# A change to a kernel

A Trainium2 kernel in raw Bass. Each change is traced through the code before it is run; then its result is given, and at the end why.

## The inputs

The reference program's inputs, by name, type and shape:

~~~text
dense_ctx: float32 [1024, 16]
ids: int32 [1024, 32]
tbl_0: float32 [1250, 64]
tbl_1: float32 [125000, 64]
tbl_2: float32 [1250, 64]
tbl_3: float32 [12500, 64]
tbl_4: float32 [12500, 64]
tbl_5: float32 [12500, 64]
tbl_6: float32 [1000, 64]
tbl_7: float32 [1250, 64]
tbl_8: float32 [125000, 64]
tbl_9: float32 [125000, 64]
tbl_10: float32 [1250, 64]
tbl_11: float32 [1000, 64]
tbl_12: float32 [1250, 64]
tbl_13: float32 [12500, 64]
tbl_14: float32 [1000, 64]
tbl_15: float32 [1250, 64]
tbl_16: float32 [1250, 64]
tbl_17: float32 [1000, 64]
tbl_18: float32 [12500, 64]
tbl_19: float32 [1000, 64]
tbl_20: float32 [1000, 64]
tbl_21: float32 [12500, 64]
tbl_22: float32 [1250, 64]
tbl_23: float32 [12500, 64]
tbl_24: float32 [1000, 64]
tbl_25: float32 [1250, 64]
tbl_26: float32 [1250, 64]
tbl_27: float32 [1000, 64]
tbl_28: float32 [1250, 64]
tbl_29: float32 [1250, 64]
tbl_30: float32 [1250, 64]
tbl_31: float32 [1250, 64]
W_top1: float32 [208, 512]
b_top1: float32 [512]
W_top2: float32 [512, 256]
b_top2: float32 [256]
W_top3: float32 [256, 1]
L0_rec_W0: float32 [128, 1024]
L0_rec_b0: float32 [128]
L0_rec_W1: float32 [128, 2048]
L0_rec_b1: float32 [128]
~~~

## The kernel

This version passes the check below.

~~~python
from contextlib import ExitStack
import concourse.bass as bass
from concourse import mybir
F32 = mybir.dt.float32
F32R = mybir.dt.float32r
I32 = mybir.dt.int32
ALU = mybir.AluOpType
ACT = mybir.ActivationFunctionType
AX = mybir.AxisListType
P = 128
B = 1024
F = 32
D = 64
O = 128
H = O // 2
DENSE = 16
H1, H2 = 512, 256
BC = B // P
DPC = 4
C = DPC * P
GPB = D // DPC
T = BC * GPB
SHIFTS = F // 2
SLOTS = [("L1", 0), ("L1", 1), ("L0", 0), ("L1", 2), ("L0", 1),
         ("L1", 3), ("L1", 4), ("L1", 5), ("L1", 6), ("L1", 7)]
NS = len(SLOTS)
LAG = 5
LOW_LAG = 2
NZ = 5
PLAIN = 16
LATE = 5
WHO_FIRST = "NVNVVNVNVN"
WHO = "GVGGVGVGVG"
def slots_of(t):
    if isinstance(t, int) and t < 0:
        return [s for s in range(NS) if SLOTS[s][0] == "L0"]
    if isinstance(t, int) and t == T - 1:
        return [s for s in range(NS) if SLOTS[s][0] == "L1"]
    return list(range(NS))
def who(t, s, first):
    return (WHO_FIRST if (t < PLAIN if isinstance(t, int) else first) else WHO)[s]
def count(which, t, s, first):
    if isinstance(t, int):
        return sum(who(u, v, None) in which for u in range(-1, t + 1) for v in slots_of(u) if u < t or v <= s)
    t0 = 0 if first else PLAIN
    each = sum(w in which for w in (WHO_FIRST if first else WHO))
    return t * each + (count(which, t0, s, None) - t0 * each)
def cin_tower(nc, dense, ids, tables, w0, b0, w1, b1, wt1, bt1, wt2, bt2, wt3, out):
    ctx = ExitStack()
    with ctx:
        def sb(name, shape, dt=F32):
            return ctx.enter_context(nc.sbuf_tensor(name, shape, dt))
        def ps(name, shape):
            return ctx.enter_context(nc.psum_tensor(name, shape, F32))
        def sem(name):
            return ctx.enter_context(nc.semaphore(name))
        emb = sb("emb", [P, BC * F, D])
        ids_sb = sb("ids_sb", [P, BC, F], I32)
        stage = sb("stage", [P, DPC, 2, 2, F], F32R)
        xhl = sb("xhl", [P, 2, C], F32R)
        x4 = sb("x4", [P, C])
        sq = sb("sq", [P, C])
        sq_r = sb("sq_r", [P, C], F32R)
        z = sb("z", [P, NZ, 2, C])
        z_hi = sb("z_hi", [P, NZ, 2, C], F32R)
        z_lo = sb("z_lo", [P, NZ, 2, C], F32R)
        hid2 = sb("hid2", [P, 2, C])
        direct = sb("direct", [P, C])
        rel1 = sb("rel1", [P, 2, C])
        acc0 = sb("acc0", [P, BC, C // 2])
        acc1 = sb("acc1", [P, BC, C // 2])
        ident = sb("ident", [P, P])
        ident_r = sb("ident_r", [P, P], F32R)
        sel_r = sb("sel_r", [P, F, H], F32R)
        rot_r = sb("rot_r", [P, SHIFTS, F], F32R)
        rep_r = sb("rep_r", [P, 4, F], F32R)
        w0_t = sb("w0_t", [P, SHIFTS // 4, O])
        w0_hi = sb("w0_hi", [P, SHIFTS // 4, O], F32R)
        w0_lo = sb("w0_lo", [P, SHIFTS // 4, O], F32R)
        w1_hi = sb("w1_hi", [P, F // 2, O], F32R)
        w1_lo = sb("w1_lo", [P, F // 2, O], F32R)
        w0_sq = sb("w0_sq", [P, O])
        w0_sq_r = sb("w0_sq_r", [P, O], F32R)
        w1_t = sb("w1_t", [P, F // 2, O])
        b0_sb = sb("b0_sb", [P, 1])
        b1_sb = sb("b1_sb", [P, 1])
        wt3_sb = sb("wt3_sb", [P, H2 // P])
        bt1_sb = sb("bt1_sb", [P, H1 // P])
        bt2_sb = sb("bt2_sb", [P, H2 // P])
        wt1a = sb("wt1a", [P, H1])
        scr = z[:, :, :, :].rearrange("p a b c -> p (a b c)")
        w0_sb, w0_sym = scr[:, 0:F * F], scr[:, F * F:2 * F * F]
        w0_pair = scr[:, 2 * F * F:2 * F * F + SHIFTS * F].rearrange("p (s i) -> p s i", i=F)
        w0_diag = scr[:, 3 * F * F:3 * F * F + P].rearrange("p (r i) -> p r i", i=F)
        fold = scr[:, 4 * F * F:4 * F * F + 2 * F]
        w1_sb = acc1[:, :, :].rearrange("p a b -> p (a b)")
        w1_mh = acc0[:, :, :].rearrange("p a b -> p (a b)")
        top = emb[:, :, :].rearrange("p a d -> p (a d)")
        feat_a, feat_b = top[:, 0:B], top[:, B:2 * B]
        h1_sb = top[:, 2 * B:2 * B + 4 * B].rearrange("p (k b) -> p k b", b=B)
        h2_sb = top[:, 6 * B:8 * B].rearrange("p (k b) -> p k b", b=B)
        y_sb = top[0:1, 8 * B:9 * B]
        off = LATE * F * D
        wt1b = top[:, off:off + H1]
        off += H1
        wt2_sb = top[:, off:off + H1 // P * H2].rearrange("p (k n) -> p k n", n=H2)
        off += H1 // P * H2
        dense_sb = top[:, off:off + BC * DENSE].rearrange("p (c f) -> p c f", f=DENSE)
        pair = [ps(f"pair{i}", [P, 2, C]) for i in range(2)]
        p_out1 = ps("p_out1", [P, 2, C])
        p_out0 = ps("p_out0", [P, C])
        p_x = ps("p_x", [P, C])
        ids_loaded = sem("ids_loaded")
        w_loaded = sem("w_loaded")
        top_loaded = sem("top_loaded")
        gathered = [sem(f"gathered{i}") for i in range(BC)]
        emb_ready = sem("emb_ready")
        pool_made = sem("pool_made")
        ident_ready = sem("ident_ready")
        consts_ready = sem("consts_ready")
        w0_added = sem("w0_added")
        w0_folded = sem("w0_folded")
        w_turned = sem("w_turned")
        w_copied = sem("w_copied")
        acc_cleared = sem("acc_cleared")
        hi_staged = sem("hi_staged")
        w_split = sem("w_split")
        sq_ready = sem("sq_ready")
        zh_ready = sem("zh_ready")
        zl_vector = sem("zl_vector")
        zl_pool = sem("zl_pool")
        staged = sem("staged")
        transposed = sem("transposed")
        xhl_ready = sem("xhl_ready")
        quad_ready = sem("quad_ready")
        x4_ready = sem("x4_ready")
        selected = sem("selected")
        z_ready = sem("z_ready")
        contracted = sem("contracted")
        out0_ready = sem("out0_ready")
        hid_ready = sem("hid_ready")
        direct_ready = sem("direct_ready")
        direct_used = sem("direct_used")
        rel1_ready = sem("rel1_ready")
        rel1_used = sem("rel1_used")
        dense_turned = sem("dense_turned")
        feat_cleared = sem("feat_cleared")
        feat_ready = sem("feat_ready")
        top_mm = sem("top_mm")
        top_act = sem("top_act")
        stored = sem("stored")
        block = ctx.enter_context(nc.Block())
        def steps(eng, step):
            step(0)
            step(1)
            with eng.Fori(1, PLAIN // 2, 1) as i:
                step(2 * i, 0, True)
                step(2 * i + 1, 1, True)
            step(PLAIN)
            step(PLAIN + 1)
            with eng.Fori(PLAIN // 2 + 1, T // 2 - 1, 1) as i:
                step(2 * i, 0, False)
                step(2 * i + 1, 1, False)
            step(T - 2)
            step(T - 1)
        def has(t, k):
            return not isinstance(t, int) or 0 <= t + k < T
        BATCHES = [1, 4, 4, 4, 4, 4]
        TOP_ACTS = 2 * (H1 // P) + 2 * (H2 // P) + 2
        def turned(n):
            return pair[n % 2][:, 0, :]
        TOP_BANKS = [pair[0][:, 0, :], pair[0][:, 1, :], pair[1][:, 0, :], pair[1][:, 1, :]]
        def top_bank(n):
            return TOP_BANKS[n % 4]
        def pos(t, s):
            if isinstance(t, int):
                return count("NVG", t, s, None) - 1
            return t * NS + (pos(0, s))
        def at(t, p, s, n):
            return pos(t, s) % n if isinstance(t, int) else (p * NS + pos(0, s)) % n
        def lagged(t, p, first, n, lag):
            slots = slots_of(t)
            if n >= lag:
                return t, p, first, slots[n - lag]
            if not has(t, -1):
                before = [(-1, 1, None, s) for s in slots_of(-1)]
                k = len(before) - lag + n
                return before[k] if k >= 0 else None
            return t - 1, 1 - p, first, NS - lag + n
        def rest(t, p, lag):
            return [(t, p, None, s) for s in slots_of(t)[-lag:]]
        W_LOADS = 4
        TOP_LOADS = 9
        @block.sync
        def _(sp):
            sp.dma_start(ids_sb[:, :, :], ids.rearrange("(c p) f -> p c f", p=P)).then_inc(ids_loaded, 16)
            sp.dma_start(w0_sb, w0).then_inc(w_loaded, 16)
            sp.dma_start(w1_sb, w1).then_inc(w_loaded, 16)
            sp.dma_start(b0_sb[:, :], b0.rearrange("(p a) -> p a", a=1)).then_inc(w_loaded, 16)
            sp.dma_start(b1_sb[:, :], b1.rearrange("(p a) -> p a", a=1)).then_inc(w_loaded, 16)
            sp.wait_ge(feat_cleared, 1)
            sp.dma_start(wt1a[0:DENSE, :], wt1[O + H:O + H + DENSE, :]).then_inc(top_loaded, 16)
            sp.dma_start(wt1a[H:P, :], wt1[0:H, :]).then_inc(top_loaded, 16)
            sp.dma_start(wt3_sb[:, :], wt3.rearrange("(k p) n -> p (k n)", p=P),
                         allow_slow_non_contiguous=True).then_inc(top_loaded, 16)
            sp.dma_start(bt1_sb[:, :], bt1.rearrange("(k p) -> p k", p=P),
                         allow_slow_non_contiguous=True).then_inc(top_loaded, 16)
            sp.dma_start(bt2_sb[:, :], bt2.rearrange("(k p) -> p k", p=P),
                         allow_slow_non_contiguous=True).then_inc(top_loaded, 16)
            sp.wait_ge(staged, (LATE + 1) * GPB)
            sp.dma_start(wt1b[:, :], wt1[H:H + O, :]).then_inc(top_loaded, 16)
            sp.dma_start(wt2_sb[:, :, :], wt2.rearrange("(k p) n -> p k n", p=P)).then_inc(top_loaded, 16)
            sp.dma_start(dense_sb[:, :, :], dense.rearrange("(c p) f -> p c f", p=P)).then_inc(top_loaded, 16)
            sp.wait_ge(top_act, TOP_ACTS)
            sp.dma_start(out.rearrange("b a -> a b"), y_sb).then_inc(stored, 16)
            sp.wait_ge(stored, 16)
        @block.gpsimd
        def _(pool):
            def gather(c):
                for f in range(F):
                    pool.indirect_dma_start(
                        emb[:, c * F + f, :], None, tables[f],
                        bass.IndirectOffsetOnAxis(ap=ids_sb[:, c, f:f + 1], axis=0),
                    ).then_inc(gathered[c], 16)
            made = [0]
            def after(ins):
                made[0] += 1
                ins.then_inc(pool_made, 1)
                pool.wait_ge(pool_made, made[0])
            pool.wait_ge(ids_loaded, 16)
            gather(0)
            after(pool.memset(ident[:, :], 0.0))
            pool.affine_select(out=ident[:, :], in_=ident[:, :], compare_op=ALU.not_equal, fill=1.0, base=0,
                               pattern=[[-1, P]], channel_multiplier=1).then_inc(ident_ready, 1)
            after(pool.memset(fold[:, :], 0.0))
            for base in range(F, -P, -F):
                after(pool.affine_select(out=fold[:, :], in_=fold[:, :], compare_op=ALU.not_equal, fill=1.0,
                                         base=base, pattern=[[-1, 2 * F]], channel_multiplier=1))
            pool.tensor_copy(fold[:, 0:1], fold[:, 0:1]).then_inc(ident_ready, 1)
            for c in range(BC):
                if c + 1 < BC:
                    gather(c + 1)
                pool.wait_ge(gathered[c], 16 * F)
                pool.sem_inc(emb_ready, 1)
            def low_part(t, p, first, s):
                if who(t, s, first) != "G":
                    return
                pool.wait_ge(zh_ready, count("VG", t, s, first))
                buf = at(t, p, s, NZ)
                pool.tensor_tensor(z_lo[:, buf, :, :], z[:, buf, :, :], z_hi[:, buf, :, :],
                                   ALU.subtract).then_inc(zl_pool, 1)
            def step(t, p=None, first=None):
                p = t % 2 if p is None else p
                for s in slots_of(t):
                    low_part(t, p, first, s)
            step(PLAIN)
            step(PLAIN + 1)
            with pool.Fori(PLAIN // 2 + 1, T // 2 - 1, 1) as i:
                step(2 * i, 0, False)
                step(2 * i + 1, 1, False)
            step(T - 2)
            step(T - 1)
        @block.scalar
        def _(act):
            act.wait_ge(w_loaded, 16 * W_LOADS)
            for n in range(len(BATCHES)):
                act.wait_ge(w_turned, n + 1)
                width = BATCHES[n] * O
                if n == 0:
                    full, high = w0_sq[:, :], w0_sq_r[:, :]
                elif n == 1:
                    full, high = (w[:, :, :].rearrange("p a b -> p (a b)") for w in (w0_t, w0_hi))
                else:
                    full, high = (w[:, 4 * (n - 2):4 * (n - 1), :].rearrange("p a b -> p (a b)")
                                  for w in (w1_t, w1_hi))
                nc.scalar.copy(full, turned(n)[:, 0:width]).then_inc(w_copied, 1)
                nc.scalar.copy(high, turned(n)[:, 0:width]).then_inc(w_copied, 1)
            def stage_high(t):
                act.wait_ge(emb_ready, t // GPB + 1)
                if not isinstance(t, int) or t > 0:
                    act.wait_ge(transposed, t)
                src = emb[:, bass.ds((t // GPB) * F, F), bass.ds((t % GPB) * DPC, DPC)].rearrange("p f d -> p d f")
                nc.scalar.copy(stage[:, :, :, 0, :],
                               src.unsqueeze(2).to_broadcast([P, DPC, 2, F])).then_inc(hi_staged, 1)
            def copy_xhl(t, p):
                act.wait_ge(transposed, t + 1)
                nc.scalar.copy(xhl[:, p, :], p_x[:, :]).then_inc(xhl_ready, 1)
            def copy_x4(t):
                act.wait_ge(quad_ready, t + 1)
                if not isinstance(t, int) or t > 0:
                    act.wait_ge(out0_ready, t)
                nc.scalar.copy(x4[:, :], p_x[:, :]).then_inc(x4_ready, 1)
                nc.scalar.activation(sq[:, :], p_x[:, :], ACT.Square).then_inc(x4_ready, 1)
                act.wait_ge(x4_ready, 3 * t + 2)
                nc.scalar.copy(sq_r[:, :], sq[:, :]).then_inc(x4_ready, 1)
            def relu_out0(t, p):
                act.wait_ge(out0_ready, t + 1)
                if not isinstance(t, int) or t > 1:
                    act.wait_ge(z_ready, pos(t - 2, NS - 1) + 1)
                nc.scalar.activation(hid2[0:H, p, :], p_out0[0:H, :], ACT.Relu,
                                     bias=b0_sb[0:H, :]).then_inc(hid_ready, 1)
                nc.scalar.activation(hid2[H:P, p, :], p_out0[0:H, :], ACT.Relu,
                                     bias=b0_sb[0:H, :]).then_inc(hid_ready, 1)
                if not isinstance(t, int) or t > 0:
                    act.wait_ge(direct_used, 2 * t)
                nc.scalar.activation(direct[H:P, :], p_out0[H:P, :], ACT.Relu,
                                     bias=b0_sb[H:P, :]).then_inc(direct_ready, 1)
            def relu_out1(t, p):
                act.wait_ge(contracted, pos(t, NS - 1) + 1)
                if not isinstance(t, int) or t > 1:
                    act.wait_ge(rel1_used, 2 * (t - 1))
                nc.scalar.activation(rel1[:, p, :], p_out1[:, p, :], ACT.Relu,
                                     bias=b1_sb[:, :]).then_inc(rel1_ready, 1)
            def high_part(t, p, first, s):
                if who(t, s, first) == "N":
                    return
                act.wait_ge(z_ready, pos(t, s) + 1)
                if not isinstance(t, int) or pos(t, s) >= NZ:
                    act.wait_ge(contracted, pos(t, s) + 1 - NZ)
                buf = at(t, p, s, NZ)
                nc.scalar.copy(z_hi[:, buf, :, :], z[:, buf, :, :]).then_inc(zh_ready, 1)
            stage_high(0)
            copy_xhl(0, 0)
            copy_x4(0)
            for s in slots_of(-1):
                high_part(-1, 1, None, s)
            stage_high(1)
            relu_out0(0, 0)
            def step(t, p=None, first=None):
                p = t % 2 if p is None else p
                if has(t, 1):
                    copy_xhl(t + 1, 1 - p)
                for n, s in enumerate(slots_of(t)):
                    high_part(t, p, first, s)
                    if n == 0 and has(t, 1):
                        copy_x4(t + 1)
                    if n == LAG - 1 and has(t, -1):
                        relu_out1(t - 1, 1 - p)
                    if n == 6 and has(t, 2):
                        stage_high(t + 2)
                if has(t, 1):
                    relu_out0(t + 1, 1 - p)
            steps(act, step)
            relu_out1(T - 1, (T - 1) % 2)
            done = 0
            act.wait_ge(top_loaded, 16 * (TOP_LOADS - 1))
            for half in range(2):
                cols = slice(half * C, (half + 1) * C)
                for k in range(H1 // P):
                    done += 1
                    act.wait_ge(top_mm, done)
                    nc.scalar.activation(h1_sb[:, k, cols], top_bank(done - 1), ACT.Relu,
                                         bias=bt1_sb[:, k:k + 1]).then_inc(top_act, 1)
            for half in range(2):
                cols = slice(half * C, (half + 1) * C)
                for k in range(H2 // P):
                    done += 1
                    act.wait_ge(top_mm, done)
                    nc.scalar.activation(h2_sb[:, k, cols], top_bank(done - 1), ACT.Relu,
                                         bias=bt2_sb[:, k:k + 1]).then_inc(top_act, 1)
            for half in range(2):
                done += 1
                act.wait_ge(top_mm, done)
                nc.scalar.copy(y_sb[:, half * C:(half + 1) * C],
                               top_bank(done - 1)[0:1, :]).then_inc(top_act, 1)
        @block.vector
        def _(dve):
            nc.vector.memset(wt1a[:, :], 0.0).then_inc(feat_cleared, 1)
            dve.wait_ge(ident_ready, 2)
            nc.vector.tensor_copy(ident_r[:, :], ident[:, :])
            nc.vector.tensor_copy(sel_r[:, :, :], fold[:, 0:F].unsqueeze(2).to_broadcast([P, F, H]))
            for s in range(SHIFTS):
                nc.vector.tensor_copy(rot_r[:, s, :], fold[:, s + 1:s + 1 + F])
            nc.vector.tensor_copy(rep_r[:, :, :],
                                  fold[:, 0:F].unsqueeze(1).to_broadcast([P, 4, F])).then_inc(consts_ready, 1)
            dve.wait_ge(w_loaded, 16 * W_LOADS)
            v = w0_sb.rearrange("p (i j) -> p i j", j=F)
            nc.vector.tensor_tensor(w0_sym.rearrange("p (i j) -> p i j", j=F), v,
                                    w0_sb.rearrange("p (i j) -> p j i", j=F), ALU.add).then_inc(w0_added, 1)
            nc.vector.tensor_copy(w1_mh.rearrange("p (m h) -> p m h", h=H),
                                  w1_sb.rearrange("p (h m) -> p m h", m=F))
            for r in range(4):
                nc.vector.tensor_scalar(w0_diag[:, r, :], w0_sb[:, 0:F * F:F + 1], 1.0, None, ALU.mult)
            dve.wait_ge(w0_added, 1)
            for s in range(1, SHIFTS + 1):
                scale = 0.5 if s == SHIFTS else 1.0
                split = F - s
                nc.vector.tensor_scalar(w0_pair[:, s - 1, 0:split], w0_sym[:, s:s + (F + 1) * (split - 1) + 1:F + 1],
                                        scale, None, ALU.mult)
                start = (F + 1) * split + s - F
                last = nc.vector.tensor_scalar(w0_pair[:, s - 1, split:F],
                                               w0_sym[:, start:start + (F + 1) * (s - 1) + 1:F + 1],
                                               scale, None, ALU.mult)
            last.then_inc(w0_folded, 1)
            for n in range(len(BATCHES)):
                dve.wait_ge(w_copied, 2 * (n + 1))
                if n == 0:
                    for q in (1, 3):
                        rows = slice(q * F, (q + 1) * F)
                        last = nc.vector.tensor_tensor(w0_sq_r[rows, :], w0_sq[rows, :], w0_sq_r[rows, :],
                                                       ALU.subtract)
                elif n == 1:
                    last = nc.vector.tensor_tensor(w0_lo[:, :, :], w0_t[:, :, :], w0_hi[:, :, :], ALU.subtract)
                else:
                    k = slice(4 * (n - 2), 4 * (n - 1))
                    last = nc.vector.tensor_tensor(w1_lo[:, k, :], w1_t[:, k, :], w1_hi[:, k, :], ALU.subtract)
                last.then_inc(w_split, 1)
            def stage_low(t):
                dve.wait_ge(hi_staged, t + 1)
                src = emb[:, bass.ds((t // GPB) * F, F), bass.ds((t % GPB) * DPC, DPC)].rearrange("p f d -> p d f")
                nc.vector.tensor_tensor(stage[:, :, :, 1, :], src.unsqueeze(2).to_broadcast([P, DPC, 2, F]),
                                        stage[:, :, :, 0, :], ALU.subtract).then_inc(staged, 1)
            def squares_low(t):
                dve.wait_ge(x4_ready, 3 * (t + 1))
                nc.vector.tensor_tensor(sq_r[H:P, :], sq[H:P, :], sq_r[H:P, :], ALU.subtract).then_inc(sq_ready, 1)
            def multiply(t, p, first, s, other):
                g = pos(t, s)
                dve.wait_ge(selected, g + 1)
                if not isinstance(t, int) or g >= NZ:
                    dve.wait_ge(contracted, g + 1 - NZ)
                nc.vector.tensor_tensor(z[:, at(t, p, s, NZ), :, :], pair[at(t, p, s, 2)][:, :, :],
                                        other.unsqueeze(1).to_broadcast([P, 2, C]),
                                        ALU.mult).then_inc(z_ready, 1)
            def low_part(entry):
                if entry is None or who(entry[0], entry[3], entry[2]) != "V":
                    return
                t, p, first, s = entry
                dve.wait_ge(zh_ready, count("VG", t, s, first))
                buf = at(t, p, s, NZ)
                nc.vector.tensor_tensor(z_lo[:, buf, :, :], z[:, buf, :, :], z_hi[:, buf, :, :],
                                        ALU.subtract).then_inc(zl_vector, 1)
            def add_up(t, acc, src, used):
                for half in range(2):
                    if half or not isinstance(t, int) or t > 0:
                        dve.wait_ge(used, 2 * t + half)
                    dst = acc[:, bass.ds(t // GPB, 1), :]
                    nc.vector.tensor_tensor(dst, dst, src[:, half * (C // 2):(half + 1) * (C // 2)].unsqueeze(1),
                                            ALU.add).then_inc(used, 1)
            def add_direct(t):
                dve.wait_ge(direct_ready, t + 1)
                add_up(t, acc0[H:P, :, :], direct[H:P, :], direct_used)
            def add_rel1(t, p):
                dve.wait_ge(rel1_ready, t + 1)
                add_up(t, acc1[:, :, :], rel1[:, p, :], rel1_used)
            stage_low(0)
            squares_low(0)
            for s in slots_of(-1):
                multiply(-1, 1, None, s, x4[:, :])
            for s in slots_of(-1):
                low_part((-1, 1, None, s))
            stage_low(1)
            dve.wait_ge(w_turned, len(BATCHES))
            nc.vector.memset(acc0[:, :, :], 0.0).then_inc(acc_cleared, 1)
            nc.vector.memset(acc1[:, :, :], 0.0).then_inc(acc_cleared, 1)
            dve.wait_ge(acc_cleared, 2)
            def step(t, p=None, first=None):
                p = t % 2 if p is None else p
                for n, s in enumerate(slots_of(t)):
                    kind, k = SLOTS[s]
                    if s == 0:
                        dve.wait_ge(hid_ready, 2 * (t + 1))
                    if (kind, k) == ("L0", 0):
                        dve.wait_ge(x4_ready, 3 * (t + 1) + 1)
                    multiply(t, p, first, s, x4[:, :] if kind == "L0" else hid2[:, p, :])
                    entry = lagged(t, p, first, n, LOW_LAG)
                    if entry is not None and (not isinstance(entry[0], int) or entry[0] >= 0):
                        low_part(entry)
                    if s == 1:
                        add_direct(t)
                    if s == 5 and has(t, 1):
                        squares_low(t + 1)
                    if s == 7 and has(t, 2):
                        stage_low(t + 2)
                    if s == LAG + 1 and has(t, -1):
                        add_rel1(t - 1, 1 - p)
            steps(dve, step)
            for entry in rest(T - 1, (T - 1) % 2, LOW_LAG):
                low_part(entry)
            add_rel1(T - 1, (T - 1) % 2)
            dve.wait_ge(rel1_used, 2 * T)
            dve.wait_ge(direct_used, 2 * T)
            nc.vector.memset(feat_a[:, :], 0.0).then_inc(feat_cleared, 1)
            dve.wait_ge(feat_cleared, 2)
            nc.vector.tensor_reduce(feat_a[H:P, :].rearrange("p (c b) -> p c b", b=P),
                                    acc0[H:P, :, :].rearrange("p c (d b) -> p c b d", b=P),
                                    AX.X, ALU.add).then_inc(feat_ready, 1)
            for half in range(2):
                dve.wait_ge(dense_turned, half + 1)
                nc.vector.tensor_copy(feat_a[0:DENSE, half * C:(half + 1) * C],
                                      p_out0[0:DENSE, :] if half == 0 else p_x[0:DENSE, :]).then_inc(feat_ready, 1)
            nc.vector.tensor_reduce(feat_b[:, :].rearrange("p (c b) -> p c b", b=P),
                                    acc1[:, :, :].rearrange("p c (d b) -> p c b d", b=P),
                                    AX.X, ALU.add).then_inc(feat_ready, 1)
        @block.tensor
        def _(pe):
            pe.wait_ge(ident_ready, 1)
            pe.wait_ge(w0_folded, 1)
            for n, batch in enumerate(BATCHES):
                if n >= 2:
                    pe.wait_ge(w_copied, 2 * (n - 1))
                for a in range(batch):
                    if n == 0:
                        src = w0_diag.rearrange("p r i -> p (r i)")
                    elif n == 1:
                        src = w0_pair[:, 4 * a:4 * a + 4, :].rearrange("p s i -> p (s i)")
                    else:
                        j = 4 * (n - 2) + a
                        src = w1_mh[:, j * P:(j + 1) * P]
                    last = nc.tensor.transpose(turned(n)[:, a * O:(a + 1) * O], src, ident[:, :])
                last.then_inc(w_turned, 1)
            pe.wait_ge(w_copied, 2 * len(BATCHES))
            pe.wait_ge(w_split, len(BATCHES))
            pe.wait_ge(consts_ready, 1)
            def transpose_chunk(t):
                pe.wait_ge(staged, t + 1)
                if not isinstance(t, int) or t > 0:
                    pe.wait_ge(x4_ready, 3 * t)
                for d in range(DPC):
                    last = nc.tensor.matmul(p_x[:, d * P:(d + 1) * P], stage[:, d, :, :, :].rearrange("p c l f -> p (c l f)"), ident_r[:, :],
                                            start=True, stop=True)
                last.then_inc(transposed, 1)
            def quadruple(t, p):
                pe.wait_ge(xhl_ready, t + 1)
                nc.tensor.matmul(p_x[:, :], rep_r[0:2 * F, :, :].rearrange("p r i -> p (r i)"), xhl[0:2 * F, p, :],
                                 start=True, stop=True).then_inc(quad_ready, 1)
            def select(t, p, first, s):
                kind, k = SLOTS[s]
                g = pos(t, s)
                px = p if kind == "L1" else 1 - p
                if not isinstance(t, int) or g >= 2:
                    pe.wait_ge(z_ready, g - 1)
                for a in range(2):
                    rows = slice(a * 2 * F, (a + 1) * 2 * F)
                    j = 2 * k + a
                    pick = (sel_r[rows, 2 * j:2 * j + 2, :] if kind == "L1" else rot_r[rows, 4 * j:4 * j + 4, :]
                            ).rearrange("p a b -> p (a b)")
                    last = nc.tensor.matmul(pair[at(t, p, s, 2)][:, a, :], pick, xhl[rows, px, :],
                                            start=True, stop=True)
                last.then_inc(selected, 1)
            def squares(t):
                pe.wait_ge(sq_ready, t + 1)
                nc.tensor.matmul(p_out0[:, :], w0_sq_r[:, :], sq_r[:, :], start=False,
                                 stop=True).then_inc(out0_ready, 1)
            def contract(entry):
                if entry is None:
                    return
                t, p, first, s = entry
                kind, k = SLOTS[s]
                if (kind, k) == ("L0", 0) and (not isinstance(t, int) or t >= 0):
                    pe.wait_ge(direct_ready, t + 1)
                if (kind, k) == ("L1", 0) and (not isinstance(t, int) or t > 1):
                    pe.wait_ge(rel1_ready, t - 1)
                maker = who(t, s, first)
                if maker == "N":
                    pe.wait_ge(z_ready, pos(t, s) + 1)
                else:
                    pe.wait_ge(zh_ready, count("VG", t, s, first))
                buf = at(t, p, s, NZ)
                full, high, low = (w1_t, w1_hi, w1_lo) if kind == "L1" else (w0_t, w0_hi, w0_lo)
                dst = p_out1[:, p, :] if kind == "L1" else p_out0[:, :]
                tiles = F // 2 if kind == "L1" else SHIFTS // 4
                work = []
                for a in range(2):
                    j = 2 * k + a
                    if maker == "N":
                        work.append((full[:, j, :], z[:, buf, a, :], False))
                    else:
                        work += [(high[:, j, :], z_hi[:, buf, a, :], False), (low[:, j, :], z_hi[:, buf, a, :], False)]
                if maker != "N":
                    work += [(high[:, 2 * k + a, :], z_lo[:, buf, a, :], a == 0) for a in range(2)]
                for i, (w, x, needs_low) in enumerate(work):
                    if needs_low and maker == "V":
                        pe.wait_ge(zl_vector, count("V", t, s, first))
                    if needs_low and maker == "G":
                        pe.wait_ge(zl_pool, count("G", t, s, first))
                    last = nc.tensor.matmul(dst, w, x, start=(k == 0 and i == 0),
                                            stop=(kind == "L1" and 2 * k + 2 == tiles and i == len(work) - 1))
                last.then_inc(contracted, 1)
                if (kind, k) == ("L0", 1):
                    squares(t + 1)
            transpose_chunk(0)
            quadruple(0, 0)
            for s in slots_of(-1):
                select(-1, 1, None, s)
            for s in slots_of(-1):
                contract((-1, 1, None, s))
            def step(t, p=None, first=None):
                p = t % 2 if p is None else p
                if has(t, 1):
                    transpose_chunk(t + 1)
                for n, s in enumerate(slots_of(t)):
                    if n == 1 and has(t, 1):
                        quadruple(t + 1, 1 - p)
                    select(t, p, first, s)
                    entry = lagged(t, p, first, n, LAG)
                    if entry is not None and (not isinstance(entry[0], int) or entry[0] >= 0):
                        contract(entry)
            steps(pe, step)
            for entry in rest(T - 1, (T - 1) % 2, LAG):
                contract(entry)
            pe.wait_ge(top_loaded, 16 * (TOP_LOADS - 1))
            pe.wait_ge(direct_ready, T)
            pe.wait_ge(x4_ready, 3 * T)
            for c in range(BC):
                bank = p_out0 if c < 4 else p_x
                last = nc.tensor.transpose(bank[0:DENSE, (c % 4) * P:(c % 4 + 1) * P], dense_sb[:, c, :], ident[:, :])
                if c % 4 == 3:
                    last.then_inc(dense_turned, 1)
            pe.wait_ge(feat_ready, 4)
            done = 0
            for half in range(2):
                cols = slice(half * C, (half + 1) * C)
                for k in range(H1 // P):
                    if done >= 4:
                        pe.wait_ge(top_act, done - 3)
                    nc.tensor.matmul(top_bank(done), wt1a[:, k * P:(k + 1) * P], feat_a[:, cols], start=True, stop=False)
                    nc.tensor.matmul(top_bank(done), wt1b[:, k * P:(k + 1) * P], feat_b[:, cols], start=False,
                                     stop=True).then_inc(top_mm, 1)
                    done += 1
            for half in range(2):
                cols = slice(half * C, (half + 1) * C)
                for k in range(H2 // P):
                    pe.wait_ge(top_act, max(done - 3, 4 * (half + 1)))
                    for q in range(H1 // P):
                        last = nc.tensor.matmul(top_bank(done), wt2_sb[:, q, k * P:(k + 1) * P], h1_sb[:, q, cols],
                                                start=(q == 0), stop=(q == H1 // P - 1))
                    last.then_inc(top_mm, 1)
                    done += 1
            for half in range(2):
                cols = slice(half * C, (half + 1) * C)
                pe.wait_ge(top_act, max(done - 3, 8 + 2 * (half + 1)))
                for q in range(H2 // P):
                    last = nc.tensor.matmul(top_bank(done)[0:1, :], wt3_sb[:, q:q + 1], h2_sb[:, q, cols],
                                            start=(q == 0), stop=(q == H2 // P - 1))
                last.then_inc(top_mm, 1)
                done += 1
_FIRST = ["dense_ctx", "ids"]
_TABLES = [f"tbl_{i}" for i in range(F)]
_REST = ["L0_rec_W0", "L0_rec_b0", "L0_rec_W1", "L0_rec_b1", "W_top1", "b_top1", "W_top2", "b_top2", "W_top3"]
def kernel(**inputs):
    import numpy as np
    import concourse.bacc as bacc
    from concourse.bass_utils import run_bass_kernel_spmd
    nc = bacc.Bacc("TRN2", target_bir_lowering=False, num_devices=1)
    arrays, aps = {}, {}
    for name in _FIRST + _TABLES + _REST:
        a = np.ascontiguousarray(inputs[name])
        arrays[f"in_{name}"] = a
        aps[name] = nc.dram_tensor(f"in_{name}", a.shape, mybir.dt.from_np(a.dtype), kind="ExternalInput").ap()
    out = nc.dram_tensor("out_y", (B, 1), F32, kind="ExternalOutput").ap()
    cin_tower(nc, aps["dense_ctx"], aps["ids"], [aps[n] for n in _TABLES], *[aps[n] for n in _REST], out)
    return run_bass_kernel_spmd(nc, [arrays], core_ids=[0]).results[0]["out_y"]
~~~

## The check

Each version is built for the chip and then run in the instruction-level simulator with its race detector on. The run must end, and the outputs must be finite and agree with the reference within bounds. A version can fail by a data race, a semaphore race, a deadlock, NaN or inf, wrong values, a read of memory that it has not written, or a refusal by the build. The simulator fills memory that was never written with NaN and refuses most reads of bytes that still belong to an earlier tile.

## Change 1, to the kernel above

~~~diff
--- before.py
+++ after.py
@@ -21,7 +21,7 @@
 GPB = D // DPC
 T = BC * GPB
 SHIFTS = F // 2
-SLOTS = [("L1", 0), ("L1", 1), ("L0", 0), ("L1", 2), ("L0", 1),
+SLOTS = [("L0", 0), ("L1", 0), ("L0", 1), ("L1", 1), ("L1", 2),
          ("L1", 3), ("L1", 4), ("L1", 5), ("L1", 6), ("L1", 7)]
 NS = len(SLOTS)
 LAG = 5
@@ -30,8 +30,16 @@
 PLAIN = 16
 LATE = 5
 WHO_FIRST = "NVNVVNVNVN"
-WHO = "GVGGVGVGVG"
+WHO = "GGVGGVGGVG"
+S_STAGE = 1
+S_TURN = 4
+S_QUAD = 7
+S_OUT1 = LAG - 1
+S_L0_LAST = SLOTS.index(("L0", 1))
+S_OUT0 = S_L0_LAST + LAG
 def slots_of(t):
+    if isinstance(t, int) and t < -1:
+        return []
     if isinstance(t, int) and t < 0:
         return [s for s in range(NS) if SLOTS[s][0] == "L0"]
     if isinstance(t, int) and t == T - 1:
@@ -57,9 +65,9 @@
         emb = sb("emb", [P, BC * F, D])
         ids_sb = sb("ids_sb", [P, BC, F], I32)
         stage = sb("stage", [P, DPC, 2, 2, F], F32R)
-        xhl = sb("xhl", [P, 2, C], F32R)
+        xhl0 = sb("xhl0", [P, C], F32R)
+        xhl1 = sb("xhl1", [P, 2, C], F32R)
         x4 = sb("x4", [P, C])
-        sq = sb("sq", [P, C])
         sq_r = sb("sq_r", [P, C], F32R)
         z = sb("z", [P, NZ, 2, C])
         z_hi = sb("z_hi", [P, NZ, 2, C], F32R)
@@ -131,7 +139,9 @@
         zl_pool = sem("zl_pool")
         staged = sem("staged")
         transposed = sem("transposed")
-        xhl_ready = sem("xhl_ready")
+        xhl0_ready = sem("xhl0_ready")
+        xhl1_ready = sem("xhl1_ready")
+        squared = sem("squared")
         quad_ready = sem("quad_ready")
         x4_ready = sem("x4_ready")
         selected = sem("selected")
@@ -151,8 +161,8 @@
         stored = sem("stored")
         block = ctx.enter_context(nc.Block())
         def steps(eng, step):
-            step(0)
-            step(1)
+            for t in (-2, -1, 0, 1):
+                step(t)
             with eng.Fori(1, PLAIN // 2, 1) as i:
                 step(2 * i, 0, True)
                 step(2 * i + 1, 1, True)
@@ -182,8 +192,8 @@
             slots = slots_of(t)
             if n >= lag:
                 return t, p, first, slots[n - lag]
-            if not has(t, -1):
-                before = [(-1, 1, None, s) for s in slots_of(-1)]
+            if isinstance(t, int) and t < 1:
+                before = [(u, u % 2, None, s) for u in range(-1, t) for s in slots_of(u)]
                 k = len(before) - lag + n
                 return before[k] if k >= 0 else None
             return t - 1, 1 - p, first, NS - lag + n
@@ -282,17 +292,26 @@
                 src = emb[:, bass.ds((t // GPB) * F, F), bass.ds((t % GPB) * DPC, DPC)].rearrange("p f d -> p d f")
                 nc.scalar.copy(stage[:, :, :, 0, :],
                                src.unsqueeze(2).to_broadcast([P, DPC, 2, F])).then_inc(hi_staged, 1)
-            def copy_xhl(t, p):
+            def copy_xhl0(t):
                 act.wait_ge(transposed, t + 1)
-                nc.scalar.copy(xhl[:, p, :], p_x[:, :]).then_inc(xhl_ready, 1)
+                if not isinstance(t, int) or t > 0:
+                    act.wait_ge(selected, pos(t - 2, S_L0_LAST) + 1)
+                nc.scalar.copy(xhl0[:, :], p_x[:, :]).then_inc(xhl0_ready, 1)
+            def copy_xhl1(t, p):
+                act.wait_ge(xhl0_ready, t + 1)
+                if not isinstance(t, int) or t > 1:
+                    act.wait_ge(selected, pos(t - 2, NS - 1) + 1)
+                nc.scalar.copy(xhl1[:, p, :], xhl0[:, :]).then_inc(xhl1_ready, 1)
             def copy_x4(t):
                 act.wait_ge(quad_ready, t + 1)
                 if not isinstance(t, int) or t > 0:
+                    act.wait_ge(z_ready, pos(t - 2, S_L0_LAST) + 1)
                     act.wait_ge(out0_ready, t)
                 nc.scalar.copy(x4[:, :], p_x[:, :]).then_inc(x4_ready, 1)
-                nc.scalar.activation(sq[:, :], p_x[:, :], ACT.Square).then_inc(x4_ready, 1)
-                act.wait_ge(x4_ready, 3 * t + 2)
-                nc.scalar.copy(sq_r[:, :], sq[:, :]).then_inc(x4_ready, 1)
+                act.wait_ge(x4_ready, t + 1)
+                nc.scalar.activation(p_x[:, :], p_x[:, :], ACT.Square).then_inc(squared, 1)
+                act.wait_ge(squared, 2 * t + 1)
+                nc.scalar.copy(sq_r[:, :], p_x[:, :]).then_inc(squared, 1)
             def relu_out0(t, p):
                 act.wait_ge(out0_ready, t + 1)
                 if not isinstance(t, int) or t > 1:
@@ -319,27 +338,23 @@
                     act.wait_ge(contracted, pos(t, s) + 1 - NZ)
                 buf = at(t, p, s, NZ)
                 nc.scalar.copy(z_hi[:, buf, :, :], z[:, buf, :, :]).then_inc(zh_ready, 1)
-            stage_high(0)
-            copy_xhl(0, 0)
-            copy_x4(0)
-            for s in slots_of(-1):
-                high_part(-1, 1, None, s)
-            stage_high(1)
-            relu_out0(0, 0)
             def step(t, p=None, first=None):
                 p = t % 2 if p is None else p
-                if has(t, 1):
-                    copy_xhl(t + 1, 1 - p)
-                for n, s in enumerate(slots_of(t)):
-                    high_part(t, p, first, s)
-                    if n == 0 and has(t, 1):
-                        copy_x4(t + 1)
-                    if n == LAG - 1 and has(t, -1):
+                for s in range(NS):
+                    if s in slots_of(t):
+                        high_part(t, p, first, s)
+                    if s == 0 and has(t, 1):
+                        copy_xhl1(t + 1, 1 - p)
+                    if s == S_STAGE and has(t, 2):
+                        stage_high(t + 2)
+                    if s == S_OUT1 + 1 and has(t, -1):
                         relu_out1(t - 1, 1 - p)
-                    if n == 6 and has(t, 2):
-                        stage_high(t + 2)
-                if has(t, 1):
-                    relu_out0(t + 1, 1 - p)
+                    if s == S_TURN + 1 and has(t, 2):
+                        copy_xhl0(t + 2)
+                    if s == S_OUT0 + 1 and has(t, 1):
+                        relu_out0(t + 1, 1 - p)
+                    if s == S_QUAD + 1 and has(t, 2):
+                        copy_x4(t + 2)
             steps(act, step)
             relu_out1(T - 1, (T - 1) % 2)
             done = 0
@@ -411,8 +426,8 @@
                 nc.vector.tensor_tensor(stage[:, :, :, 1, :], src.unsqueeze(2).to_broadcast([P, DPC, 2, F]),
                                         stage[:, :, :, 0, :], ALU.subtract).then_inc(staged, 1)
             def squares_low(t):
-                dve.wait_ge(x4_ready, 3 * (t + 1))
-                nc.vector.tensor_tensor(sq_r[H:P, :], sq[H:P, :], sq_r[H:P, :], ALU.subtract).then_inc(sq_ready, 1)
+                dve.wait_ge(squared, 2 * (t + 1))
+                nc.vector.tensor_tensor(sq_r[H:P, :], p_x[H:P, :], sq_r[H:P, :], ALU.subtract).then_inc(sq_ready, 1)
             def multiply(t, p, first, s, other):
                 g = pos(t, s)
                 dve.wait_ge(selected, g + 1)
@@ -442,37 +457,30 @@
             def add_rel1(t, p):
                 dve.wait_ge(rel1_ready, t + 1)
                 add_up(t, acc1[:, :, :], rel1[:, p, :], rel1_used)
-            stage_low(0)
-            squares_low(0)
-            for s in slots_of(-1):
-                multiply(-1, 1, None, s, x4[:, :])
-            for s in slots_of(-1):
-                low_part((-1, 1, None, s))
-            stage_low(1)
             dve.wait_ge(w_turned, len(BATCHES))
             nc.vector.memset(acc0[:, :, :], 0.0).then_inc(acc_cleared, 1)
             nc.vector.memset(acc1[:, :, :], 0.0).then_inc(acc_cleared, 1)
             dve.wait_ge(acc_cleared, 2)
             def step(t, p=None, first=None):
                 p = t % 2 if p is None else p
-                for n, s in enumerate(slots_of(t)):
-                    kind, k = SLOTS[s]
-                    if s == 0:
-                        dve.wait_ge(hid_ready, 2 * (t + 1))
-                    if (kind, k) == ("L0", 0):
-                        dve.wait_ge(x4_ready, 3 * (t + 1) + 1)
-                    multiply(t, p, first, s, x4[:, :] if kind == "L0" else hid2[:, p, :])
-                    entry = lagged(t, p, first, n, LOW_LAG)
-                    if entry is not None and (not isinstance(entry[0], int) or entry[0] >= 0):
-                        low_part(entry)
-                    if s == 1:
+                slots = slots_of(t)
+                for s in range(NS):
+                    if s in slots:
+                        kind, k = SLOTS[s]
+                        if (kind, k) == ("L1", 0):
+                            dve.wait_ge(hid_ready, 2 * (t + 1))
+                        if (kind, k) == ("L0", 0):
+                            dve.wait_ge(x4_ready, t + 2)
+                        multiply(t, p, first, s, x4[:, :] if kind == "L0" else hid2[:, p, :])
+                        low_part(lagged(t, p, first, slots.index(s), LOW_LAG))
+                    if s == S_STAGE and has(t, 2):
+                        stage_low(t + 2)
+                    if s == 3 and has(t, 0):
                         add_direct(t)
-                    if s == 5 and has(t, 1):
-                        squares_low(t + 1)
-                    if s == 7 and has(t, 2):
-                        stage_low(t + 2)
-                    if s == LAG + 1 and has(t, -1):
+                    if s == S_OUT1 + 2 and has(t, -1):
                         add_rel1(t - 1, 1 - p)
+                    if s == S_QUAD + 2 and has(t, 2):
+                        squares_low(t + 2)
             steps(dve, step)
             for entry in rest(T - 1, (T - 1) % 2, LOW_LAG):
                 low_part(entry)
@@ -514,19 +522,21 @@
             def transpose_chunk(t):
                 pe.wait_ge(staged, t + 1)
                 if not isinstance(t, int) or t > 0:
-                    pe.wait_ge(x4_ready, 3 * t)
+                    pe.wait_ge(sq_ready, t)
                 for d in range(DPC):
                     last = nc.tensor.matmul(p_x[:, d * P:(d + 1) * P], stage[:, d, :, :, :].rearrange("p c l f -> p (c l f)"), ident_r[:, :],
                                             start=True, stop=True)
                 last.then_inc(transposed, 1)
-            def quadruple(t, p):
-                pe.wait_ge(xhl_ready, t + 1)
-                nc.tensor.matmul(p_x[:, :], rep_r[0:2 * F, :, :].rearrange("p r i -> p (r i)"), xhl[0:2 * F, p, :],
+            def quadruple(t):
+                pe.wait_ge(xhl0_ready, t + 1)
+                nc.tensor.matmul(p_x[:, :], rep_r[0:2 * F, :, :].rearrange("p r i -> p (r i)"), xhl0[0:2 * F, :],
                                  start=True, stop=True).then_inc(quad_ready, 1)
             def select(t, p, first, s):
                 kind, k = SLOTS[s]
                 g = pos(t, s)
-                px = p if kind == "L1" else 1 - p
+                x = xhl1[:, p, :] if kind == "L1" else xhl0[:, :]
+                if (kind, k) == ("L1", 0):
+                    pe.wait_ge(xhl1_ready, t + 1)
                 if not isinstance(t, int) or g >= 2:
                     pe.wait_ge(z_ready, g - 1)
                 for a in range(2):
@@ -534,7 +544,7 @@
                     j = 2 * k + a
                     pick = (sel_r[rows, 2 * j:2 * j + 2, :] if kind == "L1" else rot_r[rows, 4 * j:4 * j + 4, :]
                             ).rearrange("p a b -> p (a b)")
-                    last = nc.tensor.matmul(pair[at(t, p, s, 2)][:, a, :], pick, xhl[rows, px, :],
+                    last = nc.tensor.matmul(pair[at(t, p, s, 2)][:, a, :], pick, x[rows, :],
                                             start=True, stop=True)
                 last.then_inc(selected, 1)
             def squares(t):
@@ -578,29 +588,23 @@
                 last.then_inc(contracted, 1)
                 if (kind, k) == ("L0", 1):
                     squares(t + 1)
-            transpose_chunk(0)
-            quadruple(0, 0)
-            for s in slots_of(-1):
-                select(-1, 1, None, s)
-            for s in slots_of(-1):
-                contract((-1, 1, None, s))
             def step(t, p=None, first=None):
                 p = t % 2 if p is None else p
-                if has(t, 1):
-                    transpose_chunk(t + 1)
-                for n, s in enumerate(slots_of(t)):
-                    if n == 1 and has(t, 1):
-                        quadruple(t + 1, 1 - p)
-                    select(t, p, first, s)
-                    entry = lagged(t, p, first, n, LAG)
-                    if entry is not None and (not isinstance(entry[0], int) or entry[0] >= 0):
-                        contract(entry)
+                slots = slots_of(t)
+                for s in range(NS):
+                    if s in slots:
+                        select(t, p, first, s)
+                        contract(lagged(t, p, first, slots.index(s), LAG))
+                    if s == S_TURN and has(t, 2):
+                        transpose_chunk(t + 2)
+                    if s == S_QUAD and has(t, 2):
+                        quadruple(t + 2)
             steps(pe, step)
             for entry in rest(T - 1, (T - 1) % 2, LAG):
                 contract(entry)
             pe.wait_ge(top_loaded, 16 * (TOP_LOADS - 1))
             pe.wait_ge(direct_ready, T)
-            pe.wait_ge(x4_ready, 3 * T)
+            pe.wait_ge(sq_ready, T)
             for c in range(BC):
                 bank = p_out0 if c < 4 else p_x
                 last = nc.tensor.transpose(bank[0:DENSE, (c % 4) * P:(c % 4 + 1) * P], dense_sb[:, c, :], ident[:, :])
~~~

### Trace

1. The hunks, in order.
   - `SLOTS` and `WHO` are reordered. New constants give `S_STAGE`=1, `S_TURN`=4, `S_QUAD`=7, `S_OUT1`=4, `S_L0_LAST`=2, `S_OUT0`=7. `slots_of(-2)` is empty.
   - Buffers: `xhl` becomes `xhl0` (single) and `xhl1` (double). `sq` is gone.
   - Semaphores: `xhl_ready` splits in two and `squared` is new. `x4_ready` now counts 1 per chunk.
   - `steps` runs t = -2, -1, 0, 1 before the first loop. `lagged` handles integer t < 1 with a list of earlier entries.
   - ACT: `copy_xhl0`, `copy_xhl1`, in-place Square in `p_x`, prologue removed, new step order.
   - DVE: `squares_low` reads `p_x`, prologue removed, new step order.
   - PE: `transpose_chunk` waits on `sq_ready`, `quadruple` and `select` read the new buffers, prologue removed, including the explicit `contract((-1, 1, None, s))`.

2. Position numbers. `slots_of(-1)` is [0, 2], so pos(-1,0)=0 and pos(-1,2)=1. Then pos(0,s)=2+s. pos(-2,2)+1 is 0, so the waits of chunk 0 with t-2 are harmless. The symbolic form t*10+2+s agrees, and `at` holds because 10 divides by both 5 and 2.

3. Operand legality. The Square writes fp32 to PSUM from ACT, which the Trainium skill's PSUM page allows (ScalarE writes 4-byte dtypes). `squares_low` has one PSUM input and one SBUF input on DVE, also within that page's limit of one PSUM tensor. SBUF use stays the same in the xhl group (one C more) and drops one C for `sq`.

4. Step -2 by hand.
   - ACT `stage_high(0)` at s=1 and DVE `stage_low(0)` give `staged`=1.
   - PE at s=4 runs `transpose_chunk(0)`, `transposed`=1. ACT at s=5 runs `copy_xhl0(0)`, `xhl0_ready`=1.
   - PE at s=7 runs `quadruple(0)`. ACT at s=8: is `relu_out0(-1)` attempted? `has(-2, 1)` tests 0 <= -1, so no. `copy_x4(0)` runs: `x4_ready`=1, `squared`=2.
   - DVE at s=9 runs `squares_low(0)` behind `squared`>=2, `sq_ready`=1.

   Does the Square overwrite `p_x` while the x4 copy reads it? `act.wait_ge(x4_ready, t + 1)` stands between them. The next PE write of `p_x` waits on `sq_ready`.

5. Step -1, up to s=7.
   - PE selects slots 0 and 2 from `xhl0`, `selected`=2; `z_ready` is not awaited, since g is 0 and 1. `lagged` with n=0,1: `before` is empty and k=-5, -4, so nothing is contracted.
   - DVE multiplies slot 0 behind `x4_ready`>=1, then slot 2, `z_ready`=2. `low_part` gets None.
   - ACT makes `xhl1_ready`=1 at s=0 and stages chunk 1 at s=1. PE `transpose_chunk(1)` has its `sq_ready`>=1. ACT `copy_xhl0(1)` at s=5 waits for `selected`>=2, so the selects have finished with `xhl0`. PE `quadruple(1)` follows, `quad_ready`=2.

   WHO_FIRST gives N for slots 0 and 2, so `high_part` does nothing here.

6. Step -1 at s=8 on ACT. The order in code is `if s == S_OUT0 + 1 and has(t, 1): relu_out0(t + 1, 1 - p)`, then `copy_x4(t + 2)`. `has(-1, 1)` tests 0 <= 0, so `relu_out0(0, 1 - p)` is issued. Its first line is `act.wait_ge(out0_ready, 1)`. Who supplies the 1? Only `squares(0)`, called by `contract` for entry (-1, slot 2) of kind ("L0", 1).

7. When does PE reach that contract? The removed prologue had contracted both entries before step 0. Now only `lagged` does. For t=0 `before` holds the two entries of step -1, and k = 2 - 5 + n: entry 0 at n=3, entry 1 at n=4. So `squares(0)` comes after the selects of step 0 at n=0 to 4, positions 2 to 6.

8. Can PE pass those selects? `select` waits `z_ready` >= g-1.
   - Position 2 needs 1, met.
   - Position 3 is ("L1", 0); it needs `xhl1_ready`>=1 and `z_ready`>=2, both met.
   - Position 4 needs `z_ready`>=3.

   The third increment is DVE's multiply of (0, slot 0).

9. Can DVE give it? Before step 0, DVE finishes step -1 at s=9 with `squares_low(1)`: `dve.wait_ge(squared, 4)`. `squared` is 2; the next two come from `copy_x4(1)`, which stands behind `relu_out0(0)` in ACT's stream. Even past this, slot 0 of step 0 waits `x4_ready`>=2, also from `copy_x4(1)`.

   The cycle: ACT waits for `out0_ready`; PE must pass position 4, waiting on `z_ready`=3; DVE waits on `squared`=4; ACT must pass its wait to produce it.

10. Would swapping the order of the two ACT calls matter? `copy_x4(1)` itself waits `out0_ready`>=1, so it stays stuck. Also DVE at slot 1 of step 0 waits `hid_ready`>=2, which leads back to `relu_out0(0)`. So PE's position 5, needing `z_ready`>=4, would be stuck before n=4 as well. The loop is closed in several ways. GpSimd supplies none of these semaphores.

11. Steady state, briefly. At middle t, entry (t, slot 2) is contracted at n=7 and `relu_out0(t+1)` follows at s=8, which fits. Only the start, where step -1 has two slots and pushes its contractions into step 0, breaks the match. At T-1, `slots.index(s)` handles the eight slots and `rest` drains five.

12. Could an earlier race appear before the stall? `xhl0` is overwritten at s=5 of step -1 after `transposed`>=2, which comes through `staged`>=2 and `hi_staged`>=2 from ACT's `stage_high(1)`, issued after `copy_xhl1(0)` read `xhl0`, and after `selected`>=2. `stage` is rewritten after `transposed`>=1, and `sq_r` is not rewritten for chunk 1 before the stall. The z scratch is overwritten by DVE only after its new-position `w_turned` wait. None is seen.

13. Weighing: the cycle of steps 6 to 9 depends on no timing and arises before step 0 ends. The forecast is a deadlock, whether caught at build or when the simulator stops.

Verdict before the run: it deadlocks (chance of passing: 2 in 100).

### Result

The version deadlocked.

~~~text
DeadlockException: Deadlock detected!
simulate(): machine quiescent with 51 timeline(s) still parked — deadlock:
  core 0 I-1050: parked on SemWait { wait: SyncWait { sync_type: semaphore, id: 136, ant_name: Some("out0_ready"), wait_mode: sem_ge_imm, wait_value: Some(1), wait_reg: None }, receive_overhead_ns: 8 }
  core 0 I-1887: parked on SemWait { wait: SyncWait { sync_type: semaphore, id: 130, ant_name: Some("squared"), wait_mode: sem_ge_imm, wait_value: Some(4), wait_reg: None }, receive_overhead_ns: 7 }
  core 0 I-2801: parked on SemWait { wait: SyncWait { sync_type: semaphore, id: 134, ant_name: Some("z_ready"), wait_mode: sem_ge_imm, wait_value: Some(3), wait_reg: None }, receive_overhead_ns: 29 }
[cut]
~~~

## Trying a fix

Steps 6 to 9 of the trace already found it: ACT's `out0_ready` wait for 1, DVE's `squared` wait for 4 and PE's `z_ready` wait for 3 close the cycle. The repair must contract both entries of step -1 inside that step, and once only.

~~~diff
--- before.py
+++ after.py
@@ -595,5 +595,10 @@
                     if s in slots:
                         select(t, p, first, s)
-                        contract(lagged(t, p, first, slots.index(s), LAG))
+                        entry = lagged(t, p, first, slots.index(s), LAG)
+                        if entry is not None and (not isinstance(entry[0], int) or entry[0] >= 0):
+                            contract(entry)
+                    if s == S_OUT0 and not has(t, 0):
+                        for entry in rest(t, p, LAG):
+                            contract(entry)
                     if s == S_TURN and has(t, 2):
                         transpose_chunk(t + 2)
~~~

At `S_OUT0` of step -1, `z_ready` is 2 and `sq_ready` is 1, so both contractions and `squares(0)` run and `out0_ready` reaches 1. ACT then makes `x4_ready` 2 and `squared` 4. The filter stops step 0 from contracting them again, so `contracted` keeps its position order, and step -2 has no entries. The risk is a fault hidden later, in the reuse of `p_x` or in the eight-slot last step; the recounted waits there hold. Chance of passing: 90 in 100.

The patched version passed the check.

The run confirms that contracting both entries of step -1 at `S_OUT0` removes the deadlock, and that no second fault lay behind it in the check; the patched version was not run on a chip. It cures the fault: `squares(0)` now stands in PE's stream ahead of every PE wait that depends on it. The later steps keep the change's order, and only the deferral into step 0 is given up. The try's "must contract both entries of step -1 inside that step" is too strict: against this deadlock they need only stand in PE's stream ahead of the select of position 4. By the same waits, draining both after that step's `s` loop would also do.

## Why change 1 failed

The rule is that an engine may not wait on a count whose increment stands, in another engine's stream, behind a wait that the first engine must still help to meet. It comes from the code's own waits: `relu_out0(0)` takes its count from `squares(0)`, which `contract` calls only after the second entry of step -1.

Before the change, the explicit prologue contracted both entries ahead of step 0, which kept that signal clear of step 0's selects.

A chip would hang too: the same waits cannot be satisfied, which the Trainium skill's debugging page lists as a cause of hangs (not run).

The trace in hindsight. The forecast was right, by the true cause. Steps 6 to 9 decided it, and their values recount as given.

Step 3 is false in "SBUF use stays the same in the xhl group": that group grows from 2C to 3C; only with `sq` removed is the total unchanged. Step 1 is false in saying that `WHO` is reordered: it goes from six G and four V to seven G and three V. Step 2 speaks of waits of chunk 0 with t-2, but the guards `t > 0` and `t > 1` leave them out, so none is issued. None of these slips touches the cycle.

The result settles that no race or build refusal was reported before the stall in that run. Step 11's steady state was not reached by the failing run; the patched version runs the same middle steps and passed. No step rested on left-out lines.

To carry over. When a software pipeline's prologue is folded into a shortened first step, check for each lagged drain that no wait ahead of it in its own engine's stream depends, through any other engine, on what the drain signals.
